# A change to a kernel

A Trainium2 kernel in raw Bass. Each change is traced through the code before it is run; then its result is given, and at the end why.

## The inputs

The reference program's inputs, by name, type and shape:

~~~text
L0_attn_x: float32 [16, 512, 256]
L0_attn_W_in: float32 [512, 256]
L0_attn_W_state: float32 [128, 256]
L0_attn_W_dt: float32 [128, 256]
L0_attn_b_dt: float32 [128]
L0_attn_A_log: float32 [128]
L0_attn_W_C: float32 [256, 128]
L0_attn_D: float32 [256]
L0_attn_W_out: float32 [256, 256]
L0_ffn_W_r: float32 [256, 256]
L0_ffn_W_k: float32 [256, 256]
L0_ffn_W_v: float32 [256, 256]
L0_ffn_mu_r: float32 [256]
L0_ffn_mu_k: float32 [256]
L0_c: float32 [16, 256]
L0_wmod: float32 [256, 1536]
~~~

## The kernel

This version passes the check below. Parts that the changes do not touch are left out, as marked.

~~~python
from contextlib import ExitStack
import numpy as np
import concourse.bass as bass
from concourse import mybir
F32 = mybir.dt.float32
F32R = mybir.dt.float32r
BF16 = mybir.dt.bfloat16
ALU = mybir.AluOpType
ACT = mybir.ActivationFunctionType
P = 128
EPS = 1e-5
RATE_EPS = 1e-4
DT_MAX = 10.0
GATE_MIN = 0.25
def before(eng, sem, count):
    if count > 0:
        eng.wait_ge(sem, count)
def adaln_block(nc, x_tok_d, x_ch_d, w_d, wmod_d, c_d, cols_d, ident_d, out_d):
    NB, T, C = x_tok_d.shape
    CH = C // P
    TT = T // P
    NS = P
    EXP_MAX = float(np.expm1(DT_MAX))
    with ExitStack() as ctx:
        def sb(name, shape, dt=F32):
            return ctx.enter_context(nc.sbuf_tensor(name, shape, dt))
        def sem(name):
            return ctx.enter_context(nc.semaphore(name))
        def sems(name, n=CH):
            return [sem(f"{name}{i}") for i in range(n)]
# ... lines 31 to 34 left out
        IN_U, DT_STATE, GATE = 0, C, C + 2 * NS
        MIX_K, MIX_R, MIX_V, OUT = 0, C, 2 * C, 3 * C
# ... lines 37 to 40 left out
        wl_hi = sb("wl_hi", [P, CH, 4 * C], F32R)
        wy_hi = sb("wy_hi", [P, C], F32R)
        wy_lo = sb("wy_lo", [P, C], F32R)
        wl_lo = sb("wl_lo", [P, CH, 4 * C], F32R)
# ... lines 45 to 58 left out
        SHIFT1, SCALE1, GATE1, SHIFT2, SCALE2, GATE2 = 0, 2, 4, 6, 8, 10
        KEY, REC = 0, 1
        x_tok = sb("x_tok", [P, 3, TT, C])
        x_ch = sb("x_ch", [P, 2, CH, T])
        x1 = sb("x1", [P, 3, CH, T])
        stats1 = sb("stats1", [P, 2, TT, 6])
        mv1 = sb("mv1", [P, 2, TT, 2])
        spread1 = sb("spread1", [P, 2, 2, TT])
        rstd1 = sb("rstd1", [P, 2, TT])
        shift1 = sb("shift1", [P, 2, TT])
        xn1 = sb("xn1", [P, TT, C])
        stats2 = sb("stats2", [P, 2, TT, 6])
        mv2 = sb("mv2", [P, 2, 5, TT])
        rstd2 = sb("rstd2", [P, 2, TT])
        xn2 = sb("xn2", [P, TT, C])
        shift2 = sb("shift2", [P, TT])
        neg_mean2 = sb("neg_mean2", [P, TT])
        h = sb("h", [P, 2, CH, T])
        h_hi = sb("h_hi", [P, CH, T], F32R)
        h_lo = sb("h_lo", [P, CH, T], F32R)
        dt = sb("dt", [P, T])
        decay = sb("decay", [P, T])
        state = sb("state", [P, T])
        state_hi = sb("state_hi", [P, T], F32R)
        state_lo = sb("state_lo", [P, T], F32R)
        silu = sb("silu", [P, CH, T])
        z = sb("z", [P, CH, T])
        z_hi = sb("z_hi", [P, CH, T], F32R)
        z_lo = sb("z_lo", [P, CH, T], F32R)
        prev = sb("prev", [P, 2, CH, T + 1])
        xk = sb("xk", [P, CH, T])
        xk_hi = sb("xk_hi", [P, CH, T], F32R)
        xk_lo = sb("xk_lo", [P, CH, T], F32R)
        xr = sb("xr", [P, CH, T])
        xr_hi = sb("xr_hi", [P, CH, T], F32R)
        xr_lo = sb("xr_lo", [P, CH, T], F32R)
        k_act = sb("k_act", [P, CH, T])
        k_hi = sb("k_hi", [P, CH, T], F32R)
        k_lo = sb("k_lo", [P, CH, T], F32R)
        r_gate = sb("r_gate", [P, CH, T])
        x2 = wmod[:].rearrange("p a b -> p (a b)")[:, 0:2 * CH * T].rearrange("p (q c t) -> p q c t", q=2, c=CH)
        WHOLE, LAST = 2, NB - 1
        slot = [ctx.enter_context(nc.psum_tensor(f"slot{i}", [P, CH, T], F32)) for i in range(4)]
        ps_front, ps_y = slot[0], slot[0]
        ps_o, ps_r = slot[1], slot[1]
        ps_n = slot[2]
        def ps_h(k):
            return slot[1] if 0 < k <= WHOLE else slot[0]
        def ps_gate(k):
            return slot[3] if k <= WHOLE else slot[2]
        def ps_x1(k):
            return (slot[2] if k == 0 else slot[3] if k < LAST else slot[0])[:].rearrange("p a b -> p (a b)").rearrange("p (t c) -> p t c", t=TT)
        def ps_v(k):
            return slot[3] if k < LAST else slot[2]
        def ps_k(k):
            return slot[2] if k < LAST else slot[0]
        s_w, s_wgate, s_wl, s_wy = sem("w_in"), sem("w_gate_in"), sem("w_late_in"), sem("w_y_in")
        s_wmod, s_wmod2, s_cols, s_c, s_id = sem("wmod_first_in"), sem("wmod_rest_in"), sem("cols_in"), sem("c_in"), sem("ident_in")
        s_xt = sems("x_tok_in", 3)
        s_xc = sems("x_ch_in", 2)
        s_out = sems("x2_out", 2)
        zeros_ok, consts_ok, csilu_ok, front_ps, front_ok = sem("zeros_ok"), sem("consts_ok"), sem("csilu_ok"), sem("front_ps"), sem("front_ok")
        mod1_ps, mod1_ok, mod_ps, mod_ok, mod_step = sem("mod1_ps"), sem("mod1_ok"), sem("mod_ps"), sem("mod_ok"), sem("mod_step")
        rate_step, rate_exp, rate_ln, rate_ok = sem("rate_step"), sem("rate_exp"), sem("rate_ln"), sem("rate_ok")
        wsplit_hi, wsplit_lo = sem("wsplit_hi"), sem("wsplit_lo")
        wl_hi_ok, wl_lo_ok, wy_hi_ok, wy_lo_ok = sem("wl_hi_ok"), sem("wl_lo_ok"), sem("wy_hi_ok"), sem("wy_lo_ok")
        mix_step, mix_ok = sem("mix_step"), sem("mix_ok")
        t1_ps, dt_ps, b_ps, g_ps, y_ps, o_ps = sem("t1_ps"), sem("dt_ps"), sem("b_ps"), sem("g_ps"), sem("y_ps"), sem("o_ps")
        t2_ps, t3_half_ps, t3_ps, k_half_ps, k_ps, r_ps, v_half_ps, v_ps = sem("t2_ps"), sem("t3_half_ps"), sem("t3_ps"), sem("k_half_ps"), sem("k_ps"), sem("r_ps"), sem("v_half_ps"), sem("v_ps")
        xn1a_ok, h0_ok, h_ok, hhi_ok, e_ok, l_ok, decay_ok = sem("xn1a_ok"), sem("h0_ok"), sem("h_ok"), sem("hhi_ok"), sem("e_ok"), sem("l_ok"), sem("decay_ok")
        shi_ok, silu_ok, tanh_ok, khi_ok, relu_ok, kact_ok = sem("shi_ok"), sem("silu_ok"), sem("tanh_ok"), sem("khi_ok"), sem("relu_ok"), sem("kact_ok")
        zhi_ok, prev_ok, xkhi_ok, xrhi_ok = sems("zhi_ok"), sems("prev_ok"), sems("xkhi_ok"), sems("xrhi_ok")
        st1_ok, mv1_ok, xn1b_ok = sem("st1_ok"), sem("mv1_ok"), sem("xn1b_ok")
        st2_ok, halves2_ok, spread2_ok, mv2_ok = sem("st2_ok"), sem("halves2_ok"), sem("spread2_ok"), sem("mv2_ok")
        xn2a_ok, xn2b_ok = sem("xn2a_ok"), sem("xn2b_ok")
        shift2_ok, half_k_ok = sem("shift2_ok"), sems("half_k_ok")
        half_relu_ok = sems("half_relu_ok")
        khi_half_ok = sems("khi_half_ok")
        clip_ok, drive_ok, state_ok, yg_ok, rv_ok = sem("clip_ok"), sem("drive_ok"), sem("state_ok"), sem("yg_ok"), sem("rv_ok")
        z_ok, x1_ok, xk_ok, xr_ok, x2_ok = sems("z_ok"), sems("x1_ok"), sems("xk_ok"), sems("xr_ok"), sems("x2_ok")
        spread1_ok, slo_ok, rstd1_ok, shift1_ok, rstd2_ok, first_ok = sem("spread1_ok"), sem("slo_ok"), sem("rstd1_ok"), sem("shift1_ok"), sem("rstd2_ok"), sem("first_ok")
        hlo_ok, zlo_ok, xklo_ok, xrlo_ok, klo_ok = sems("hlo_ok"), sems("zlo_ok"), sems("xklo_ok"), sems("xrlo_ok"), sems("klo_ok")
        def col(j):
            return cols[:, j:j + 1]
        def mod_at(j, k):
            return mod[:, j, k:k + 1]
        def live(k):
            return 0 <= k < NB
        STEPS = range(3, NB + 4)
        def split(k):
            return WHOLE <= k < LAST
        block = ctx.enter_context(nc.Block())
        @block.sync
        def _(sp):
            def load_tokens(k):
                sp.dma_start(x_tok[:, k % 3], x_tok_d[k].rearrange("(t p) c -> p t c", p=P)).then_inc(s_xt[k % 3], 16)
            def load_channels(k):
                sp.dma_start(x_ch[:, k % 2], x_ch_d[k].rearrange("(c p) t -> p c t", p=P)).then_inc(s_xc[k % 2], 16)
            load_tokens(0)
            w_early_d = w_d[:, 0:CH * 3 * C].rearrange("p (c n) -> p c n", c=CH)
            sp.dma_start(w_early[:, :, 0:GATE], w_early_d[:, :, 0:GATE]).then_inc(s_w, 16)
            wmod_cols = wmod_d.rearrange("(c p) n -> p c n", p=P)
            sp.dma_start(wmod[:, :, 0:2 * C], wmod_cols[:, :, 0:2 * C]).then_inc(s_wmod, 16)
            sp.dma_start(w_early[:, :, GATE:], w_early_d[:, :, GATE:]).then_inc(s_wgate, 16)
            load_tokens(1)
            sp.dma_start(w_y, w_d[:, CH * 7 * C:]).then_inc(s_wy, 16)
            sp.dma_start(wmod[:, :, 2 * C:], wmod_cols[:, :, 2 * C:]).then_inc(s_wmod2, 16)
            load_tokens(2)
            sp.dma_start(w_in[:, CH * 3 * C:CH * 7 * C], w_d[:, CH * 3 * C:CH * 7 * C]).then_inc(s_wl, 16)
            load_channels(0)
            load_channels(1)
            for s in range(0, NB + 4):
                a, b, d = s, s - 1, s - 3
                if live(a + 3) and live(a):
                    sp.wait_ge(xn1a_ok, a + 1)
                    sp.wait_ge(xn1b_ok, a + 1)
                    load_tokens(a + 3)
                if live(d):
                    if d < NB - 1:
                        sp.wait_ge(x2_ok[1], d + 1)
                        sp.wait_ge(x2_ok[0], d + 1)
                        sp.dma_start(out_d[d].rearrange("(c p) t -> p c t", p=P), x2[:, d % 2]).then_inc(s_out[d % 2], 16)
                    else:
                        for c in (0, 1):
                            sp.wait_ge(x2_ok[c], d + 1)
                            sp.dma_start(out_d[d, c * P:(c + 1) * P], x2[:, d % 2, c]).then_inc(s_out[d % 2], 16)
                if live(b) and live(b + 2):
                    sp.wait_ge(x1_ok[0], b + 1)
                    sp.wait_ge(x1_ok[1], b + 1)
                    load_channels(b + 2)
            sp.wait_ge(s_out[0], 16 * (NB // 2))
            sp.wait_ge(s_out[1], 16 * (NB // 2 + 1))
        @block.tensor
        def _(pe):
            def half(outs, w, at, x, c, first=False, last=False):
                for d, out in enumerate(outs):
                    ins = nc.tensor.matmul(out, w[:, c, at + d * P:at + (d + 1) * P], x[:, c, :], start=first, stop=last)
                return ins
            def to_channels(out, x, tiles=range(TT)):
                for c in range(CH):
                    for t in tiles:
                        last = nc.tensor.transpose(out[:, c, t * P:(t + 1) * P], x[:, t, c * P:(c + 1) * P], ident[:])
                return last
            def modulation(first, n, out):
                for j in range(n):
                    for c in range(CH):
                        last = nc.tensor.matmul(out[:, j * NB:(j + 1) * NB], wmod[:, c, (first + j) * P:(first + j + 1) * P],
                                                c_silu[:, c * NB:(c + 1) * NB], start=(c == 0), stop=(c == CH - 1))
                return last
            def keep_warm(out, n):
                for _ in range(n):
                    nc.tensor.matmul(out, zeros[:, 0:P], zeros[:], start=True, stop=True)
            dt_out, b_out = [ps_front[:, 0, :]], [ps_front[:, 1, :]]
            o_out = [ps_o[:, d, :] for d in range(CH)]
            r_out = [ps_r[:, d, :] for d in range(CH)]
            def v_out(k):
                return [ps_v(k)[:, d, :] for d in range(CH)]
            def first_norm(k):
                pe.wait_ge(xn1a_ok, k + 1)
                pe.wait_ge(xn1b_ok, k + 1)
                if 0 < k <= WHOLE:
                    before(pe, x1_ok[0], k - 1)
                    before(pe, x1_ok[1], k - 1)
                else:
                    before(pe, z_ok[0], k)
                    before(pe, z_ok[1], k)
                to_channels(ps_h(k), xn1).then_inc(t1_ps, 1)
            def state_out(k):
                pe.wait_ge(state_ok, k + 1)
                for i in range(CH):
                    last = nc.tensor.matmul(ps_y[:, i, :], w_y[:, i * P:(i + 1) * P], state[:], start=True, stop=True)
                last.then_inc(y_ps, 1)
            def attention_out(k, i):
                pe.wait_ge(h_ok, k + 2)
                pe.wait_ge(z_ok[i], k + 1)
                last = half(o_out, w_late, OUT, z, i, first=(i == 0), last=(i == CH - 1))
                if i == CH - 1:
                    last.then_inc(o_ps, 1)
            def front_high(k):
                for i in range(CH):
                    half(dt_out, wf_hi, 0, h_hi, i, first=(i == 0))
                    half(dt_out, wf_lo, 0, h_hi, i)
                for i in range(CH):
                    half(b_out, wf_hi, NS, h_hi, i, first=(i == 0))
                    half(b_out, wf_lo, NS, h_hi, i)
            def gate_high(k):
                g_out = [ps_gate(k)[:, d, :] for d in range(CH)]
                for i in range(CH):
                    half(g_out, wf_hi, 2 * NS, h_hi, i, first=(i == 0))
                    half(g_out, wf_lo, 2 * NS, h_hi, i)
            def gate_low(k):
                pe.wait_ge(hlo_ok[0], k)
                pe.wait_ge(hlo_ok[1], k)
                g_out = [ps_gate(k)[:, d, :] for d in range(CH)]
                half(g_out, wf_hi, 2 * NS, h_lo, 0)
                half(g_out, wf_hi, 2 * NS, h_lo, 1, last=True).then_inc(g_ps, 1)
            def front_low(k):
                pe.wait_ge(hlo_ok[0], k)
                pe.wait_ge(hlo_ok[1], k)
                half(dt_out, wf_hi, 0, h_lo, 0)
                half(dt_out, wf_hi, 0, h_lo, 1, last=True).then_inc(dt_ps, 1)
                half(b_out, wf_hi, NS, h_lo, 0)
                half(b_out, wf_hi, NS, h_lo, 1, last=True).then_inc(b_ps, 1)
# ... lines 262 to 285 left out
            pe.wait_ge(csilu_ok, 1)
            modulation(0, 4, slot[2][:, 0, :]).then_inc(mod1_ps, 1)
            pe.wait_ge(s_id, 16)
            first_norm(0)
# ... lines 290 to 305 left out
            first_norm(1)
            modulation(7, 5, slot[2][:, 1, 3 * NB:]).then_inc(mod_ps, 1)
            pe.wait_ge(s_wl, 16)
            attention_out(0, 0)
# ... lines 310 to 333 left out
            for s in STEPS:
                a, b, c, d = s, s - 1, s - 2, s - 3
                if d == LAST:
# ... lines 337 to 339 left out
                    for j in range(CH):
                        for i in range(CH):
                            pe.wait_ge(xk_ok[i], d + 1)
                            last = half([k_out[j]], w_late, MIX_K + j * P, xk, i, first=(i == 0), last=(i == CH - 1))
                        last.then_inc(k_half_ps if j == 0 else k_ps, 1)
                    pe.wait_ge(klo_ok[0], d)
                    half(v_out(d - 1), wl_hi, MIX_V, k_lo, 0)
                    pe.wait_ge(klo_ok[1], d)
                    half(v_out(d - 1), wl_hi, MIX_V, k_lo, 1, last=True).then_inc(v_ps, 1)
                elif live(d):
                    if d == 0:
# ... lines 351 to 366 left out
                if split(c):
                    pe.wait_ge(zlo_ok[1], c - WHOLE + 1)
                    half(o_out, wl_hi, OUT, z_lo, 1, last=True).then_inc(o_ps, 1)
                if live(b) and b > WHOLE:
                    pe.wait_ge(hhi_ok, b)
# ... lines 372 to 381 left out
                if live(d) and d < LAST:
                    pe.wait_ge(xklo_ok[1], d + 1)
                    half(k_out, wl_hi, MIX_K, xk_lo, 1, last=True).then_inc(k_ps, 1)
                if live(b) and b > WHOLE:
                    pe.wait_ge(hlo_ok[0], b)
# ... lines 387 to 391 left out
                if live(d):
                    pe.wait_ge(xrhi_ok[0], d + 1)
                    if not live(c):
                        pe.wait_ge(tanh_ok, d)
                    half(r_out, wl_hi, MIX_R, xr_hi, 0, first=True)
                    half(r_out, wl_lo, MIX_R, xr_hi, 0)
# ... lines 398 to 412 left out
                if live(b):
                    if split(b):
# ... lines 415 to 417 left out
                        for i in range(CH):
                            nc.tensor.matmul(ps_y[:, i, :], wy_hi[:, i * P:(i + 1) * P], state_hi[:], start=True, stop=False)
                            nc.tensor.matmul(ps_y[:, i, :], wy_lo[:, i * P:(i + 1) * P], state_hi[:], start=False, stop=False)
                    else:
                        state_out(b)
                if split(b):
                    pe.wait_ge(slo_ok, b - WHOLE + 1)
                    for i in range(CH):
                        last = nc.tensor.matmul(ps_y[:, i, :], wy_hi[:, i * P:(i + 1) * P], state_lo[:], start=False, stop=True)
                    last.then_inc(y_ps, 1)
                if live(c) and c < LAST:
                    pe.wait_ge(xn2a_ok, c + 1)
                    if live(b):
                        pe.wait_ge(silu_ok, b + 1)
                        if b == WHOLE:
                            pe.wait_ge(relu_ok, d + 1)
                    else:
                        pe.wait_ge(relu_ok, d + 1)
                    to_channels(ps_n, xn2, range(0, TT // 2))
                if live(d):
                    pe.wait_ge(xrlo_ok[1], d + 1)
                    half(r_out, wl_hi, MIX_R, xr_lo, 1, last=True).then_inc(r_ps, 1)
                if live(c) and c < LAST:
                    pe.wait_ge(xn2b_ok, c + 1)
                    to_channels(ps_n, xn2, range(TT // 2, TT)).then_inc(t3_ps, 1)
                if d == LAST:
                    for done in xr_ok:
                        pe.wait_ge(done, d + 1)
                    for j in range(CH):
                        for i in range(CH):
                            pe.wait_ge(khi_half_ok[i], 1)
                            half([v_out(d)[j]], wl_hi, MIX_V + j * P, k_hi, i, first=(i == 0))
                            half([v_out(d)[j]], wl_lo, MIX_V + j * P, k_hi, i)
                        for i in range(CH):
                            pe.wait_ge(klo_ok[i], d + 1)
                            last = half([v_out(d)[j]], wl_hi, MIX_V + j * P, k_lo, i, last=(i == CH - 1))
                        last.then_inc(v_half_ps if j == 0 else v_ps, 1)
                elif live(d):
                    pe.wait_ge(khi_ok, d + 1)
                    if c == LAST:
                        pe.wait_ge(x2_ok[0], d)
                        pe.wait_ge(x2_ok[1], d)
                    for i in range(CH):
                        half(v_out(d), wl_hi, MIX_V, k_hi, i, first=(i == 0))
                        half(v_out(d), wl_lo, MIX_V, k_hi, i)
                        if c == LAST and i == 0:
                            pe.wait_ge(relu_ok, d + 1)
                            pe.wait_ge(xn2a_ok, c + 1)
                            pe.wait_ge(xn2b_ok, c + 1)
                            for j in range(CH):
                                for t in range(TT):
                                    last = nc.tensor.transpose(ps_n[:, j, t * P:(t + 1) * P], xn2[:, t, j * P:(j + 1) * P], ident[:])
                                last.then_inc(t3_half_ps if j == 0 else t3_ps, 1)
                if live(a):
                    first_norm(a)
                if live(d) and d < LAST - 1:
                    pe.wait_ge(klo_ok[0], d + 1)
                    half(v_out(d), wl_hi, MIX_V, k_lo, 0)
                if live(b):
                    before(pe, tanh_ok, d + 1 if live(d) else 0)
                    if split(b):
                        if b == WHOLE:
# ... lines 480 to 486 left out
                if live(d) and d < LAST - 1:
                    pe.wait_ge(klo_ok[1], d + 1)
                    half(v_out(d), wl_hi, MIX_V, k_lo, 1, last=True).then_inc(v_ps, 1)
                if split(b):
                    pe.wait_ge(zhi_ok[1], b - WHOLE + 1)
# ... lines 492 to 497 left out
        def _(act):
# ... lines 499 to 504 left out
            act.wait_ge(rate_step, 2)
            nc.scalar.activation(rate[:, 1:2], rate[:, 0:1], ACT.Exp, scale=-1.0).then_inc(rate_exp, 1)
            act.wait_ge(rate_exp, 1)
            nc.scalar.activation(rate[:, 2:3], rate[:, 1:2], ACT.Ln, bias=1.0).then_inc(rate_ln, 1)
            def gate(k):
                act.wait_ge(r_ps, k + 1)
                before(act, rv_ok, k)
                nc.scalar.activation(r_gate[:], ps_r[:], ACT.Tanh, scale=0.5).then_inc(tanh_ok, 1)
            def ln1_apply(k):
                act.wait_ge(shift1_ok, k + 1)
                before(act, t1_ps, k)
                for t in range(TT // 2):
                    last = nc.scalar.activation(xn1[:, t, :], x_tok[:, k % 3, t, :], ACT.Identity,
                                                bias=shift1[:, k % 2, t:t + 1], scale=rstd1[:, k % 2, t:t + 1])
                last.then_inc(xn1a_ok, 1)
            def previous(mix, i, k):
                return nc.scalar.activation(prev[:, mix, i, 1:T + 1], ps_n[:, i, :], ACT.Identity,
                                            bias=mod_at(SHIFT2 + i, k), scale=mix_prev[:, mix, i, k:k + 1])
            def modulated(k, i):
                return nc.scalar.activation(h[:, k % 2, i, :], ps_h(k)[:, i, :], ACT.Identity, bias=mod_at(SHIFT1 + i, k), scale=mod_at(SCALE1 + i, k))
            def rounded_h(k):
                act.wait_ge(h_ok, k + 1)
                before(act, g_ps, k if k > 1 else 0)
                nc.scalar.copy(h_hi[:], h[:, k % 2]).then_inc(hhi_ok, 1)
            def exponential(k):
                act.wait_ge(dt_ps, k + 1)
                nc.scalar.activation(dt[:], ps_front[:, 0, :], ACT.Exp, bias=col(B_DT)).then_inc(e_ok, 1)
            def decays(k):
                act.wait_ge(clip_ok, k + 1)
                nc.scalar.activation(dt[:], dt[:], ACT.Ln, bias=1.0).then_inc(l_ok, 1)
                act.wait_ge(l_ok, k + 1)
                before(act, state_ok, k)
                if k == 0:
                    act.wait_ge(rate_ok, 1)
                nc.scalar.activation(decay[:], dt[:], ACT.Exp, scale=rate[:, 0:1]).then_inc(decay_ok, 1)
            def rounded_xk(k, i):
                act.wait_ge(xk_ok[i], k + 1)
                if i == 0:
                    before(act, k_ps, k)
                nc.scalar.copy(xk_hi[:, i], xk[:, i]).then_inc(xkhi_ok[i], 1)
            def gate_silu(k):
                act.wait_ge(g_ps, k + 1)
                before(act, yg_ok, k)
                nc.scalar.activation(silu[:], ps_gate(k)[:], ACT.Silu).then_inc(silu_ok, 1)
# ... lines 549 to 559 left out
            for at in (MIX_K, MIX_R):
                nc.scalar.copy(wl_hi[:, :, at:at + C], w_late[:, :, at:at + C]).then_inc(wl_hi_ok, 1)
            act.wait_ge(t1_ps, 2)
            modulated(1, 0)
# ... lines 564 to 570 left out
            for at in (MIX_V, OUT):
                nc.scalar.copy(wl_hi[:, :, at:at + C], w_late[:, :, at:at + C]).then_inc(wl_hi_ok, 1)
            act.wait_ge(s_wy, 16)
            nc.scalar.copy(wy_hi[:], w_y).then_inc(wy_hi_ok, 1)
# ... lines 575 to 593 left out
            for s in STEPS:
# ... lines 595 to 637 left out
                if live(d):
                    if d < LAST:
                        act.wait_ge(relu_ok, d + 1)
                    else:
                        act.wait_ge(klo_ok[0], d)
                        act.wait_ge(klo_ok[1], d)
                    before(act, v_ps, d)
                    if d < LAST:
                        nc.scalar.activation(k_hi[:], k_act[:], ACT.Square).then_inc(khi_ok, 1)
                    else:
                        for i in range(CH):
                            act.wait_ge(k_half_ps if i == 0 else k_ps, 1 if i == 0 else d + 1)
                            nc.scalar.activation(k_act[:, i], ps_k(d)[:, i], ACT.Relu).then_inc(half_relu_ok[i], 1)
                            act.wait_ge(half_relu_ok[i], 1)
                            nc.scalar.activation(k_hi[:, i], k_act[:, i], ACT.Square).then_inc(khi_half_ok[i], 1)
                            nc.scalar.activation(k_act[:, i], k_act[:, i], ACT.Square).then_inc(half_k_ok[i], 1)
                if live(b):
                    if b > WHOLE:
                        gate_silu(b)
                if c == LAST:
                    act.wait_ge(shift2_ok, 1)
                    act.wait_ge(t3_ps, c)
                    for t in range(TT // 2, TT):
                        last = nc.scalar.activation(xn2[:, t, :], ps_x1(c)[:, t, :], ACT.Identity, bias=shift2[:, t:t + 1], scale=rstd2[:, c % 2, t:t + 1])
                    last.then_inc(xn2b_ok, 1)
                if live(d) and d < LAST:
                    nc.scalar.activation(k_act[:], k_act[:], ACT.Square).then_inc(kact_ok, 1)
                if live(d) and c < LAST or d == LAST:
                    gate(d)
                if live(c) and c < LAST:
                    act.wait_ge(t3_ps, c + 1)
                    before(act, xk_ok[0], c)
                    previous(KEY, 0, c)
                    before(act, xr_ok[0], c)
                    previous(REC, 0, c).then_inc(prev_ok[0], 1)
                if split(b):
                    act.wait_ge(z_ok[0], b + 1)
                    before(act, o_ps, b)
                    nc.scalar.copy(z_hi[:, 0], z[:, 0]).then_inc(zhi_ok[0], 1)
                if live(c) and c < LAST:
                    before(act, xr_ok[1], c)
                    previous(REC, 1, c)
                    before(act, xk_ok[1], c)
                    previous(KEY, 1, c).then_inc(prev_ok[1], 1)
                if c == LAST:
                    act.wait_ge(t3_half_ps, 1)
                    act.wait_ge(xk_ok[0], c)
                    previous(KEY, 0, c).then_inc(prev_ok[0], 1)
# ... lines 686 to 696 left out
        def _(dve):
            def chained(sem_, ins, steps=[0]):
                steps[0] += 1
                ins.then_inc(sem_, 1)
                dve.wait_ge(sem_, steps[0])
            def statistics(x, st, st_ok):
                for t in range(TT):
                    last = nc.vector.bn_stats(st[:, t, :], x[:, t, :])
                last.then_inc(st_ok, 1)
            def mean_variance(st, mv, st_ok, halves_ok, spread_ok, mv_ok, k):
                dve.wait_ge(st_ok, k + 1)
                nc.vector.tensor_tensor(mv[:, 2, :], st[:, :, 1], st[:, :, 4], ALU.subtract)
                nc.vector.scalar_tensor_tensor(mv[:, 3, :], st[:, :, 2], EPS * C, st[:, :, 5], ALU.add, ALU.add).then_inc(halves_ok, 1)
                dve.wait_ge(halves_ok, k + 1)
                nc.vector.scalar_tensor_tensor(mv[:, 0, :], mv[:, 2, :], -0.5, st[:, :, 1], ALU.mult, ALU.add)
                if k == LAST:
                    nc.vector.scalar_tensor_tensor(neg_mean2[:], mv[:, 2, :], 0.5, st[:, :, 1], ALU.mult, ALU.subtract)
                nc.vector.scalar_tensor_tensor(mv[:, 4, :], mv[:, 2, :], 0.25, mv[:, 2, :], ALU.mult, ALU.mult).then_inc(spread_ok, 1)
                dve.wait_ge(spread_ok, k + 1)
                nc.vector.scalar_tensor_tensor(mv[:, 1, :], mv[:, 3, :], 1.0 / C, mv[:, 4, :], ALU.mult, ALU.add).then_inc(mv_ok, 1)
            def ln1_stats(k):
                dve.wait_ge(s_xt[k % 3], 16 * (k // 3 + 1))
                statistics(x_tok[:, k % 3], stats1[:, k % 2], st1_ok)
            def ln1_mean_variance(k):
                before(dve, shift1_ok, k - 1)
                dve.wait_ge(st1_ok, k + 1)
                for t in range(TT):
                    last = nc.vector.bn_aggr(mv1[:, k % 2, t, :], stats1[:, k % 2, t, :])
                last.then_inc(mv1_ok, 1)
            def ln1_apply(k):
                dve.wait_ge(shift1_ok, k + 1)
                before(dve, t1_ps, k)
                for t in range(TT // 2, TT):
                    last = nc.vector.tensor_scalar(xn1[:, t, :], x_tok[:, k % 3, t, :], rstd1[:, k % 2, t:t + 1], shift1[:, k % 2, t:t + 1], ALU.mult, ALU.add)
                last.then_inc(xn1b_ok, 1)
            def ln2_apply(k, tiles, done):
                for t in tiles:
                    last = nc.vector.tensor_scalar(xn2[:, t, :], ps_x1(k)[:, t, :], mv2[:, k % 2, 0, t:t + 1], rstd2[:, k % 2, t:t + 1], ALU.subtract, ALU.mult)
                last.then_inc(done, 1)
            def rest_of_modulation():
# ... lines 737 to 743 left out
                nc.vector.scalar_tensor_tensor(mod[:, GATE1:GATE1 + CH, :], gate_sgn[:, 0:CH], -1.0, gate_abs[:, 0:CH], ALU.add, ALU.mult)
                nc.vector.scalar_tensor_tensor(mod[:, GATE2:GATE2 + CH, :], gate_sgn[:, 6:6 + CH], -1.0, gate_abs[:, 6:6 + CH], ALU.add, ALU.mult).then_inc(mod_ok, 1)
                for mix, mu in ((KEY, MU_K), (REC, MU_R)):
                    for i in range(CH):
# ... lines 748 to 751 left out
                last.then_inc(mix_ok, 1)
            def residual(k, i):
                nc.vector.scalar_tensor_tensor(x2[:, k % 2, i], ps_v(k)[:, i], mod_at(GATE2 + i, k), x1[:, k % 3, i, :], ALU.mult, ALU.add).then_inc(x2_ok[i], 1)
            def after_attention(k):
                dve.wait_ge(o_ps, k + 1)
                dve.wait_ge(s_xc[k % 2], 16 * (k // 2 + 1))
                for i in (1, 0):
                    before(dve, x2_ok[i], k - 2)
                    nc.vector.scalar_tensor_tensor(x1[:, k % 3, i, :], ps_o[:, i, :], mod_at(GATE1 + i, k), x_ch[:, k % 2, i, :], ALU.mult, ALU.add).then_inc(x1_ok[i], 1)
            def mixed(x, mix, i, k, done):
                nc.vector.scalar_tensor_tensor(x[:, i, :], ps_n[:, i, :], mix_now[:, mix, i, k:k + 1], prev[:, mix, i, 0:T], ALU.mult, ALU.add).then_inc(done, 1)
            def clipped(k):
                dve.wait_ge(e_ok, k + 1)
                nc.vector.tensor_scalar(dt[:], dt[:], EXP_MAX, None, ALU.min).then_inc(clip_ok, 1)
            def driven(k):
                dve.wait_ge(decay_ok, k + 1)
                dve.wait_ge(b_ps, k + 1)
                nc.vector.scalar_tensor_tensor(ps_front[:, 1, :], decay[:], 1.0, ps_front[:, 1, :], ALU.subtract, ALU.mult).then_inc(drive_ok, 1)
            def scanned(k):
                dve.wait_ge(drive_ok, k + 1)
                if split(k - 1):
                    dve.wait_ge(slo_ok, k - WHOLE)
                else:
                    before(dve, y_ps, k)
                nc.vector.tensor_tensor_scan(state[:], decay[:], ps_front[:, 1, :], 0.0, ALU.mult, ALU.subtract).then_inc(state_ok, 1)
            def gated(k):
                dve.wait_ge(y_ps, k + 1)
                dve.wait_ge(silu_ok, k + 1)
                nc.vector.tensor_tensor(ps_y[:], silu[:], ps_y[:], ALU.mult).then_inc(yg_ok, 1)
                dve.wait_ge(yg_ok, k + 1)
                dve.wait_ge(h_ok, k + 1)
                for i in range(CH):
                    if split(k - 1):
                        dve.wait_ge(zlo_ok[i], k - WHOLE)
                    else:
                        before(dve, o_ps, k)
                    nc.vector.scalar_tensor_tensor(z[:, i, :], h[:, k % 2, i, :], col(D0 + i), ps_y[:, i, :], ALU.mult, ALU.add).then_inc(z_ok[i], 1)
            def after_transpose(k):
                dve.wait_ge(t2_ps, k + 1)
                statistics(ps_x1(k), stats2[:, k % 2], st2_ok)
                before(dve, rstd2_ok, k - 1)
                mean_variance(stats2[:, k % 2], mv2[:, k % 2], st2_ok, halves2_ok, spread2_ok, mv2_ok, k)
            def normalised(k):
                dve.wait_ge(rstd2_ok, k + 1)
                before(dve, t3_ps, k)
                ln2_apply(k, range(0, TT // 2), xn2a_ok)
                if k < LAST:
                    ln2_apply(k, range(TT // 2, TT), xn2b_ok)
            def mixing(k, i):
                if i == 0:
                    dve.wait_ge(first_ok, k + 1)
                dve.wait_ge(prev_ok[i], k + 1)
                for x, mix, done, low in ((xk, KEY, xk_ok, xklo_ok), (xr, REC, xr_ok, xrlo_ok))[::1 if i == 0 else -1]:
                    before(dve, low[i], k)
                    mixed(x, mix, i, k, done[i])
            def mixing_last(k):
                dve.wait_ge(first_ok, k + 1)
                for n, (x, mix, done, low) in enumerate(((xk, KEY, xk_ok, xklo_ok), (xr, REC, xr_ok, xrlo_ok))):
                    for i in range(CH):
                        dve.wait_ge(prev_ok[i], k + 1 + n)
                        dve.wait_ge(low[i], k)
                        mixed(x, mix, i, k, done[i])
# ... lines 814 to 816 left out
            dve.wait_ge(s_cols, 16)
            nc.vector.tensor_scalar(rate[:, 1:2], col(A_LOG), -1.0, None, ALU.mult).then_inc(rate_step, 1)
            dve.wait_ge(rate_step, 1)
            nc.vector.tensor_tensor(rate[:, 0:1], rate[:, 1:2], col(A_LOG), ALU.max).then_inc(rate_step, 1)
            ln1_apply(0)
            dve.wait_ge(front_ps, 1)
            nc.vector.tensor_copy(w_front[:], slot[1][:, :, 0:2 * NS]).then_inc(front_ok, 1)
            dve.wait_ge(mod1_ps, 1)
            chained(mod_step, nc.vector.tensor_copy(mod[:, 0:4, :], slot[2][:, 0, 0:4 * NB].rearrange("p (j b) -> p j b", b=NB)))
            nc.vector.tensor_scalar(mod[:, 2:4, :], mod[:, 2:4, :], 1.0, None, ALU.add).then_inc(mod1_ok, 1)
            dve.wait_ge(front_ok, 1)
            nc.vector.tensor_copy(wf_hi[:, :, 0:2 * NS], w_front[:])
# ... lines 829 to 833 left out
            dve.wait_ge(rate_ln, 1)
            nc.vector.tensor_scalar(rate[:, 0:1], col(A_LOG), 0.0, RATE_EPS, ALU.max, ALU.add).then_inc(rate_step, 1)
            dve.wait_ge(rate_step, 3)
            nc.vector.tensor_tensor(rate[:, 0:1], rate[:, 0:1], rate[:, 2:3], ALU.add).then_inc(rate_step, 1)
            dve.wait_ge(rate_step, 4)
            nc.vector.tensor_scalar(rate[:, 0:1], rate[:, 0:1], -1.0, None, ALU.mult).then_inc(rate_ok, 1)
            ln1_stats(1)
            clipped(0)
# ... lines 842 to 872 left out
            for s in STEPS:
                a, b, c, d = s, s - 1, s - 2, s - 3
                if live(b) and b > WHOLE:
                    scanned(b)
                if live(c):
                    normalised(c)
                if live(b):
                    gated(b)
                if live(c) and c < LAST:
                    mixing(c, 0)
                    mixing(c, 1)
                if c == LAST:
                    mixing_last(c)
                if live(a + 2):
                    ln1_stats(a + 2)
                if d == LAST:
                    for i in (1,):
                        dve.wait_ge(half_k_ok[i], 1)
                        dve.wait_ge(khi_half_ok[i], 1)
                        dve.wait_ge(v_ps, d)
                        nc.vector.tensor_tensor(k_lo[:, i], k_act[:, i], k_hi[:, i].bitcast(F32), ALU.subtract).then_inc(klo_ok[i], 1)
                    dve.wait_ge(tanh_ok, d + 1)
                    dve.wait_ge(s_out[d % 2], 16 * (d // 2))
                    for i, v_done in ((0, v_half_ps), (1, v_ps)):
                        dve.wait_ge(v_done, 1 if i == 0 else d + 1)
                        nc.vector.scalar_tensor_tensor(ps_v(d)[:, i], r_gate[:, i], 1.0, ps_v(d)[:, i], ALU.add, ALU.mult).then_inc(rv_ok, 1)
                        dve.wait_ge(rv_ok, d + 1 + i)
                        residual(d, i)
                elif live(d):
                    dve.wait_ge(v_ps, d + 1)
                    dve.wait_ge(tanh_ok, d + 1)
                    nc.vector.scalar_tensor_tensor(ps_v(d)[:], r_gate[:], 1.0, ps_v(d)[:], ALU.add, ALU.mult).then_inc(rv_ok, 1)
                if live(a + 2):
                    ln1_mean_variance(a + 2)
                if b == LAST:
                    after_attention(b)
                if live(d) and d < LAST:
                    dve.wait_ge(rv_ok, d + 1)
                    before(dve, s_out[d % 2], 16 * (d // 2))
                    for i in range(CH):
                        residual(d, i)
                if live(b) and b < LAST:
                    after_attention(b)
                if live(a + 1):
                    ln1_apply(a + 1)
                if live(a):
# ... lines 919 to 921 left out
                if live(a):
                    driven(a)
        @block.gpsimd
        def _(pool):
            def low_part(lo, x, hi, there, used, done, k):
                pool.wait_ge(there, k + 1)
                before(pool, used, k)
                nc.gpsimd.tensor_tensor(lo, x, hi.bitcast(F32), ALU.subtract).then_inc(done, 1)
            def ln1_scale(k):
                pool.wait_ge(mv1_ok, k + 1)
                before(pool, xn1a_ok, k - 1)
                before(pool, xn1b_ok, k - 1)
                nc.gpsimd.tensor_scalar(spread1[:, k % 2, 0, :], mv1[:, k % 2, :, 0], -1.0, None, ALU.mult)
                nc.gpsimd.tensor_scalar(spread1[:, k % 2, 1, :], mv1[:, k % 2, :, 1], EPS, None, ALU.add).then_inc(spread1_ok, 1)
                pool.wait_ge(spread1_ok, k + 1)
                nc.gpsimd.tensor_tensor(rstd1[:, k % 2], spread1[:, k % 2, 1, :], half_neg[:], ALU.pow).then_inc(rstd1_ok, 1)
                pool.wait_ge(rstd1_ok, k + 1)
                nc.gpsimd.tensor_tensor(shift1[:, k % 2], spread1[:, k % 2, 0, :], rstd1[:, k % 2], ALU.mult).then_inc(shift1_ok, 1)
            def weight_low_part(n, at):
                pool.wait_ge(wl_hi_ok, n)
                nc.gpsimd.tensor_tensor(wl_lo[:, :, at:at + C], w_late[:, :, at:at + C], wl_hi[:, :, at:at + C].bitcast(F32), ALU.subtract).then_inc(wl_lo_ok, 1)
            nc.gpsimd.memset(zeros[:], 0.0).then_inc(zeros_ok, 1)
            pool.wait_ge(consts_ok, 1)
            def second_scale(k):
                pool.wait_ge(mv2_ok, k + 1)
                before(pool, xn2a_ok, k - 1)
                before(pool, xn2b_ok, k - 1)
                nc.gpsimd.tensor_tensor(rstd2[:, k % 2], mv2[:, k % 2, 1, :], half_neg[:], ALU.pow).then_inc(rstd2_ok, 1)
                if k == LAST:
                    pool.wait_ge(rstd2_ok, k + 1)
                    nc.gpsimd.tensor_tensor(shift2[:], neg_mean2[:], rstd2[:, k % 2], ALU.mult).then_inc(shift2_ok, 1)
                if k == 0:
                    pool.wait_ge(mix_ok, 1)
                for x_done in (*xk_ok, *xr_ok):
                    before(pool, x_done, k)
                nc.gpsimd.tensor_copy(prev[:, :, :, 0], mix_first[:, :, :, k]).then_inc(first_ok, 1)
            def low_state(k):
                pool.wait_ge(shi_ok, k - WHOLE + 1)
                pool.wait_ge(y_ps, k)
                nc.gpsimd.tensor_tensor(state_lo[:], state[:], state_hi[:].bitcast(F32), ALU.subtract).then_inc(slo_ok, 1)
            def low_h(k):
                for i in range(CH):
                    pool.wait_ge(hhi_ok, k)
                    pool.wait_ge(g_ps, k)
                    nc.gpsimd.tensor_tensor(h_lo[:, i], h[:, k % 2, i], h_hi[:, i].bitcast(F32), ALU.subtract).then_inc(hlo_ok[i], 1)
            ln1_scale(0)
            ln1_scale(1)
# ... lines 969 to 975 left out
            weight_low_part(4, OUT)
            pool.wait_ge(wy_hi_ok, 1)
            nc.gpsimd.tensor_tensor(wy_lo[:], w_y, wy_hi[:].bitcast(F32), ALU.subtract).then_inc(wy_lo_ok, 1)
            for s in STEPS:
                a, b, c, d = s, s - 1, s - 2, s - 3
# ... lines 981 to 985 left out
                if live(d):
                    low_part(xr_lo[:, 0], xr[:, 0], xr_hi[:, 0], xrhi_ok[0], r_ps, xrlo_ok[0], d)
                if b == WHOLE:
                    low_state(b)
                if c == LAST:
                    low_part(xr_lo[:, 1], xr[:, 1], xr_hi[:, 1], xrhi_ok[1], r_ps, xrlo_ok[1], d)
                if live(c):
                    second_scale(c)
                if live(d) and c != LAST:
                    low_part(xr_lo[:, 1], xr[:, 1], xr_hi[:, 1], xrhi_ok[1], r_ps, xrlo_ok[1], d)
                if split(b) and b > WHOLE:
                    low_state(b)
                if live(a + 1):
                    ln1_scale(a + 1)
                if d == LAST:
                    pool.wait_ge(half_k_ok[0], 1)
                    pool.wait_ge(khi_half_ok[0], 1)
                    pool.wait_ge(v_ps, d)
                    nc.gpsimd.tensor_tensor(k_lo[:, 0], k_act[:, 0], k_hi[:, 0].bitcast(F32), ALU.subtract).then_inc(klo_ok[0], 1)
                elif live(d):
                    for i in range(CH):
                        low_part(k_lo[:, i], k_act[:, i], k_hi[:, i], kact_ok, v_ps, klo_ok[i], d)
                if split(b):
                    for i in range(CH):
                        pool.wait_ge(zhi_ok[i], b - WHOLE + 1)
                        pool.wait_ge(o_ps, b)
                        nc.gpsimd.tensor_tensor(z_lo[:, i], z[:, i], z_hi[:, i].bitcast(F32), ALU.subtract).then_inc(zlo_ok[i], 1)
def kernel(**inputs):
    import concourse.bacc as bacc
    from concourse.bass_utils import run_bass_kernel_spmd
    a = {name.replace("L0_", "").replace("attn_", "").replace("ffn_", ""): np.asarray(v) for name, v in inputs.items()}
    C = a["x"].shape[2]
    def halves(w):
        return w.reshape(-1, P, w.shape[1]).transpose(1, 0, 2).reshape(P, -1)
    x = np.ascontiguousarray(a["x"])
    arrays = {
        "x_tok": x,
        "x_ch": np.ascontiguousarray(x.transpose(0, 2, 1)),
        "weights": np.ascontiguousarray(np.concatenate([
            halves(np.concatenate([a["W_in"][:C], a["W_dt"].T, a["W_state"].T, a["W_in"][C:].T], axis=1)),
            halves(np.concatenate([a["W_k"].T, a["W_r"].T, a["W_v"].T, a["W_out"].T], axis=1)),
# ... lines 1027 to 1036 left out
    aps = [nc.dram_tensor(name, v.shape, F32, kind="ExternalInput").ap() for name, v in arrays.items()]
    out = nc.dram_tensor("x2_out", arrays["x_ch_in"].shape, F32, kind="ExternalOutput").ap()
# ... lines 1039 to 1042 left out
~~~

## The check

Each version is built for the chip and then run in the instruction-level simulator with its race detector on. The run must end, and the outputs must be finite and agree with the reference within bounds. A version can fail by a data race, a semaphore race, a deadlock, NaN or inf, wrong values, a read of memory that it has not written, or a refusal by the build. The simulator fills memory that was never written with NaN and refuses most reads of bytes that still belong to an earlier tile.

## Change 1, to the kernel above

~~~diff
--- before.py
+++ after.py
@@ -83,6 +83,8 @@
         state_lo = sb("state_lo", [P, T], F32R)
         silu = sb("silu", [P, CH, T])
         z = sb("z", [P, CH, T])
+        rv = sb("rv", [P, T])
+        r_last = sb("r_last", [P, CH, T])
         z_hi = sb("z_hi", [P, CH, T], F32R)
         z_lo = sb("z_lo", [P, CH, T], F32R)
         prev = sb("prev", [P, 2, CH, T + 1])
@@ -112,6 +114,8 @@
             return slot[3] if k < LAST else slot[2]
         def ps_k(k):
             return slot[2] if k < LAST else slot[0]
+        quarter = [slice(0, T // 2), slice(T // 2, T)]
+        v_end = [slot[2][:, 1, 0:T // 2], slot[1][:, 1, T // 2:]]
         s_w, s_wgate, s_wl, s_wy = sem("w_in"), sem("w_gate_in"), sem("w_late_in"), sem("w_y_in")
         s_wmod, s_wmod2, s_cols, s_c, s_id = sem("wmod_first_in"), sem("wmod_rest_in"), sem("cols_in"), sem("c_in"), sem("ident_in")
         s_xt = sems("x_tok_in", 3)
@@ -127,6 +131,7 @@
         t2_ps, t3_half_ps, t3_ps, k_half_ps, k_ps, r_ps, v_half_ps, v_ps = sem("t2_ps"), sem("t3_half_ps"), sem("t3_ps"), sem("k_half_ps"), sem("k_ps"), sem("r_ps"), sem("v_half_ps"), sem("v_ps")
         xn1a_ok, h0_ok, h_ok, hhi_ok, e_ok, l_ok, decay_ok = sem("xn1a_ok"), sem("h0_ok"), sem("h_ok"), sem("hhi_ok"), sem("e_ok"), sem("l_ok"), sem("decay_ok")
         shi_ok, silu_ok, tanh_ok, khi_ok, relu_ok, kact_ok = sem("shi_ok"), sem("silu_ok"), sem("tanh_ok"), sem("khi_ok"), sem("relu_ok"), sem("kact_ok")
+        scaled_ok = sem("scaled_ok")
         zhi_ok, prev_ok, xkhi_ok, xrhi_ok = sems("zhi_ok"), sems("prev_ok"), sems("xkhi_ok"), sems("xrhi_ok")
         st1_ok, mv1_ok, xn1b_ok = sem("st1_ok"), sem("mv1_ok"), sem("xn1b_ok")
         st2_ok, halves2_ok, spread2_ok, mv2_ok = sem("st2_ok"), sem("halves2_ok"), sem("spread2_ok"), sem("mv2_ok")
@@ -179,15 +184,18 @@
                         sp.wait_ge(x2_ok[0], d + 1)
                         sp.dma_start(out_d[d].rearrange("(c p) t -> p c t", p=P), x2[:, d % 2]).then_inc(s_out[d % 2], 16)
                     else:
-                        for c in (0, 1):
-                            sp.wait_ge(x2_ok[c], d + 1)
-                            sp.dma_start(out_d[d, c * P:(c + 1) * P], x2[:, d % 2, c]).then_inc(s_out[d % 2], 16)
+                        sp.wait_ge(x2_ok[1], d + 1)
+                        sp.dma_start(out_d[d, P:, quarter[0]], x2[:, d % 2, 1, quarter[0]]).then_inc(s_out[d % 2], 16)
+                        sp.wait_ge(x2_ok[0], d + 1)
+                        sp.dma_start(out_d[d, :P], x2[:, d % 2, 0]).then_inc(s_out[d % 2], 16)
+                        sp.wait_ge(x2_ok[1], d + 2)
+                        sp.dma_start(out_d[d, P:, quarter[1]], x2[:, d % 2, 1, quarter[1]]).then_inc(s_out[d % 2], 16)
                 if live(b) and live(b + 2):
                     sp.wait_ge(x1_ok[0], b + 1)
                     sp.wait_ge(x1_ok[1], b + 1)
                     load_channels(b + 2)
             sp.wait_ge(s_out[0], 16 * (NB // 2))
-            sp.wait_ge(s_out[1], 16 * (NB // 2 + 1))
+            sp.wait_ge(s_out[1], 16 * (NB // 2 + 2))
         @block.tensor
         def _(pe):
             def half(outs, w, at, x, c, first=False, last=False):
@@ -443,7 +451,7 @@
                 if d == LAST:
                     for done in xr_ok:
                         pe.wait_ge(done, d + 1)
-                    for j in range(CH):
+                    for j in (0,):
                         for i in range(CH):
                             pe.wait_ge(khi_half_ok[i], 1)
                             half([v_out(d)[j]], wl_hi, MIX_V + j * P, k_hi, i, first=(i == 0))
@@ -451,7 +459,17 @@
                         for i in range(CH):
                             pe.wait_ge(klo_ok[i], d + 1)
                             last = half([v_out(d)[j]], wl_hi, MIX_V + j * P, k_lo, i, last=(i == CH - 1))
-                        last.then_inc(v_half_ps if j == 0 else v_ps, 1)
+                        last.then_inc(v_half_ps, 1)
+                    pe.wait_ge(x2_ok[0], d)
+                    pe.wait_ge(x2_ok[1], d)
+                    for q in range(2):
+                        at = MIX_V + P
+                        for i in range(CH):
+                            nc.tensor.matmul(v_end[q], wl_hi[:, i, at:at + P], k_hi[:, i, quarter[q]], start=(i == 0), stop=False)
+                            nc.tensor.matmul(v_end[q], wl_lo[:, i, at:at + P], k_hi[:, i, quarter[q]], start=False, stop=False)
+                        for i in range(CH):
+                            last = nc.tensor.matmul(v_end[q], wl_hi[:, i, at:at + P], k_lo[:, i, quarter[q]], start=False, stop=(i == CH - 1))
+                        last.then_inc(v_ps, 1)
                 elif live(d):
                     pe.wait_ge(khi_ok, d + 1)
                     if c == LAST:
@@ -662,8 +680,15 @@
                     last.then_inc(xn2b_ok, 1)
                 if live(d) and d < LAST:
                     nc.scalar.activation(k_act[:], k_act[:], ACT.Square).then_inc(kact_ok, 1)
-                if live(d) and c < LAST or d == LAST:
+                if live(d) and c < LAST:
                     gate(d)
+                if d == LAST:
+                    act.wait_ge(r_ps, d + 1)
+                    before(act, rv_ok, d)
+                    for i in range(CH):
+                        nc.scalar.activation(r_gate[:, i], ps_r[:, i], ACT.Tanh, scale=0.5).then_inc(tanh_ok, 1)
+                        act.wait_ge(tanh_ok, d + 1 + i)
+                        nc.scalar.activation(r_last[:, i], r_gate[:, i], ACT.Identity, bias=mod_at(GATE2 + i, d), scale=mod_at(GATE2 + i, d)).then_inc(scaled_ok, 1)
                 if live(c) and c < LAST:
                     act.wait_ge(t3_ps, c + 1)
                     before(act, xk_ok[0], c)
@@ -891,13 +916,16 @@
                         dve.wait_ge(khi_half_ok[i], 1)
                         dve.wait_ge(v_ps, d)
                         nc.vector.tensor_tensor(k_lo[:, i], k_act[:, i], k_hi[:, i].bitcast(F32), ALU.subtract).then_inc(klo_ok[i], 1)
-                    dve.wait_ge(tanh_ok, d + 1)
+                    dve.wait_ge(scaled_ok, 1)
                     dve.wait_ge(s_out[d % 2], 16 * (d // 2))
-                    for i, v_done in ((0, v_half_ps), (1, v_ps)):
-                        dve.wait_ge(v_done, 1 if i == 0 else d + 1)
-                        nc.vector.scalar_tensor_tensor(ps_v(d)[:, i], r_gate[:, i], 1.0, ps_v(d)[:, i], ALU.add, ALU.mult).then_inc(rv_ok, 1)
-                        dve.wait_ge(rv_ok, d + 1 + i)
-                        residual(d, i)
+                    dve.wait_ge(v_half_ps, 1)
+                    nc.vector.tensor_tensor(rv[:], r_last[:, 0], ps_v(d)[:, 0], ALU.mult).then_inc(rv_ok, 1)
+                    dve.wait_ge(scaled_ok, 2)
+                    for q in range(2):
+                        dve.wait_ge(v_ps, d + 1 + q)
+                        nc.vector.tensor_tensor(v_end[q], r_last[:, 1, quarter[q]], v_end[q], ALU.mult).then_inc(rv_ok, 1)
+                        dve.wait_ge(rv_ok, d + 2 + q)
+                        nc.vector.tensor_tensor(x2[:, d % 2, 1, quarter[q]], x1[:, d % 3, 1, quarter[q]], v_end[q], ALU.add).then_inc(x2_ok[1], 1)
                 elif live(d):
                     dve.wait_ge(v_ps, d + 1)
                     dve.wait_ge(tanh_ok, d + 1)
@@ -1005,6 +1033,10 @@
                 elif live(d):
                     for i in range(CH):
                         low_part(k_lo[:, i], k_act[:, i], k_hi[:, i], kact_ok, v_ps, klo_ok[i], d)
+                if d == LAST:
+                    pool.wait_ge(rv_ok, d + 1)
+                    pool.wait_ge(s_out[d % 2], 16 * (d // 2))
+                    nc.gpsimd.tensor_tensor(x2[:, d % 2, 0], rv[:], x1[:, d % 3, 0, :], ALU.add).then_inc(x2_ok[0], 1)
                 if split(b):
                     for i in range(CH):
                         pool.wait_ge(zhi_ok[i], b - WHOLE + 1)
~~~

### Trace

1. The hunks in order.
 - SBUF: new `rv` `[P, T]` and `r_last` `[P, CH, T]`, both F32.
 - Names: `quarter` cuts T in two; `v_end` is `slot[2][:, 1, 0:T // 2]` and `slot[1][:, 1, T // 2:]`.
 - Semaphore: new `scaled_ok`.
 - SP: the last store becomes three DMAs on `s_out[d % 2]`; the final wait rises from `NB // 2 + 1` to `NB // 2 + 2`.
 - PE at `d == LAST`: j=0 stays in `v_out(d)[0]`; j=1 is done in two column halves into `v_end[q]`, each with a `v_ps` increment, after waits on `x2_ok[0]` and `x2_ok[1]` at d.
 - ACT at `d == LAST`: tanh in halves (`tanh_ok`), then Identity into `r_last` (`scaled_ok`).
 - DVE at `d == LAST`: a product into `rv`, then per q a product in place in `v_end[q]` and an add into `x2`.
 - Pool at `d == LAST`: adds `rv` and `x1` into `x2[:, d % 2, 0]`, raising `x2_ok[0]`.

2. Store counts. Take NB = 8 to keep the counts small (the inputs give 16), so LAST = 7 and d % 2 = 1. The ordinary odd batches 1, 3, 5 give 48; three last stores give 96. The final wait is 16 * (4 + 2) = 96. `s_out[0]` gets batches 0, 2, 4, 6 = 64 = 16 * 4. Both counts close. The three DMAs share a semaphore, which the Trainium skill on DMA warns about for intermediate counts; the only wait above 48 is for the whole sum, so no partial count is trusted.

3. Can the waits `16 * (d // 2)` = 48 on DVE and Pool be met by a last store? The first last store needs `x2_ok[1]` at 8, which DVE raises after its own wait for 48. So 48 was complete beforehand, and Pool's wait cannot be satisfied by a substitute.

4. Gate counts on ACT. `gate(d)` in this branch now runs only with `c < LAST`; at d = 7, c = 8, so only the new branch runs. After gates 0..6 `tanh_ok` is 7. The new halves raise it to 8 and 9, with waits `d + 1 + i` = 8 and 9. Each tanh is complete before Identity reads it. `r_gate` is overwritten after `rv_ok` at 7, the DVE product of batch 6. The gate call for c == LAST falls in lines left out, untouched by the diff.

5. The arithmetic. `r_last` = GATE2 * tanh + GATE2 = GATE2 * (1 + tanh). The former value was ((tanh + 1) * v) * GATE2 + x1. The new one is `r_last * v + x1`, the same up to rounding. Output rows `P:` with `quarter[0]`, rows `:P`, and rows `P:` with `quarter[1]` tile the last batch's output completely.

6. `rv_ok` counts. It is 7 before the last batch; `rv` makes 8, q=0 makes 9, q=1 makes 10. DVE waits `d + 2 + q` = 9 and 10. Pool waits 8, which is the write of `rv`. Pool reads `rv`, written under that name by DVE just before, and `x1[:, 1, 0]`, written earlier on DVE in `after_attention(7)` and read by mixing long before. `x2_ok[0]` was raised 7 times by DVE before `rv_ok` reached 8, so the change of incrementing engine is ordered.

7. `v_ps` counts. Batches 0..6 give 7; q=0 gives 8, q=1 gives 9. DVE waits `d + 1 + q` = 8 and 9. Its `k_lo` wait for `v_ps` at 7 is met by batch 6. `x2_ok[1]` becomes 8 and 9, matching SP's waits `d + 1` and `d + 2`. No wait cycle appears: DVE raises `klo_ok[1]` before it waits for `scaled_ok`.

8. Operands. Each DVE product has one PSUM input and one SBUF input, within the Trainium skill's PSUM limit of one tensor input. Pool touches only SBUF. The new SBUF is 3T fp32 elements per partition; the total cannot be formed from the printed lines.

9. Who used `v_end[0]` before? `slot[2]` held `ps_n` for batch 7, read by ACT's `previous` and DVE's `mixing_last`. PE waits both `xr_ok` at 8, after the final `mixed` reads, and the matmuls on `xk_ok` are earlier. `prev_ok` orders the ACT reads before those. This half is covered.

10. Who used `v_end[1]` before? It lies in `slot[1]`, and `ps_o, ps_r = slot[1], slot[1]`. At d = 7 the recurrent gate's product is written by `half(r_out, ...)` with `r_ps` at 8. ACT then reads it in `activation(r_gate[:, i], ps_r[:, i], ACT.Tanh, scale=0.5)`. For i = 1 this covers `slot[1][:, 1, :]`, including columns T//2 onward.
 Question: does PE wait for that read before q=1, whose first matmul has `start=True` on those columns?

11. PE's waits between raising `r_ps` to 8 and q=1 are `xr_ok` at 8, `khi_half_ok[0]` and `[1]` at 1, `klo_ok[0]` and `[1]` at 8, and `x2_ok[0]` and `[1]` at 7. Each is followed to its source.
 - `xr_ok`: DVE `mixing_last`, before the gate product exists.
 - `khi_half_ok[i]`: ACT's Square loop, which stands before the tanh loop in ACT's program.
 - `klo_ok[0]`: Pool, after `half_k_ok[0]` and `khi_half_ok[0]`, `v_ps` at 7; again ACT's Square loop.
 - `klo_ok[1]`: DVE, after `half_k_ok[1]`, the last instruction of the Square loop; DVE's `scaled_ok` wait comes only after this increment.
 - `x2_ok` at 7: residuals of batch 6, which need `tanh_ok` at 7 only.
 None requires `tanh_ok` at 9 or `scaled_ok` at 2. No PE wait on either is printed in the last step after `r_ps`; the earlier `pe.wait_ge(tanh_ok, d)` is 7.

12. Could another chain help? PE reads nothing that ACT writes after `half_k_ok[1]`, and DVE's `v_end` products depend on PE, not the reverse. Thus ACT's read of `ps_r[:, 1]` and PE's write to `v_end[1]` are unordered. In the former code all of v for LAST went to `slot[2]`, so `slot[1]` was not rewritten after that tanh. PE has only the j=0 and q=0 matmuls as a delay, and delay is no ordering. The Trainium skill on PSUM also says a TensorE write beside a ScalarE read in one bank and quadrant is a collision, and here even the bytes coincide.

13. The reader of the other half: DVE's product on `v_end[0]` is in `slot[2]` while PE writes `slot[1]`, after the j=0 product of `slot[2][:, 0]` is finished under `v_half_ps`. PE's q=0 write and DVE's read of `ps_v(d)[:, 0]` use different channels; with T = 512, suggested by four slots of two channels filling PSUM, those are different banks. Nothing is needed from this for the verdict.

14. Weighing: counts, stores, arithmetic and operands close. The missing order between the second tanh's read of `slot[1][:, 1, T//2:]` and the q=1 matmul is absent on every schedule. The forecast is a data race in PSUM reported at the last batch; whether wrong values follow too depends on the timing.

Verdict before the run: it fails with a data race (chance of passing: 7 in 100).

### Result

The version failed with a data race.

~~~text
PsumBankConflict: PSUM bank conflict (core 0): PE WRITE(slot1) and the earlier Activation READ(slot1) both use PSUM bank 3, partitions 0-31, and nothing orders them: the earlier instruction is Activation instruction #390 and engine PE is only synchronized with Activation instructions through #387.
Prior Instruction I-3422 : ACT Activation out=[dt.float32@r_gate_set+512:[[1024, 128], [1, 512]]] in=[dt.float32@slot1_set+512:[[1024, 128], [1, 512]], 0, 0.5, 0] func=ActivationFunctionType.Tanh  update:S[tanh_ok]++1
Current Instruction I-2441 :  PE Matmult out=[dt.float32@slot1_set+768:[[1024, 128], [1, 256]]] in=[dt.float32r@k_hi_set+256:[[1024, 128], [1, 256]], dt.float32r@wl_hi_set+640:[[2048, 128], [1, 128]]] start_tensor_calc=True stop_tensor_calc=False tile_size=(128, 128) tile_position=(0, 0) 
~~~

## Trying a fix

Steps 10 to 12 found it: Activation #390 is the `Tanh` for i = 1 reading `slot1` from offset 512, the PE write at 768 is `v_end[1]`, and #387 is the last instruction before the tanh loop, known through `half_k_ok[1]`. PE must wait for `tanh_ok` at `d + 2` before q = 1.

~~~diff
--- before.py
+++ after.py
@@ -465,4 +465,6 @@
                     for q in range(2):
                         at = MIX_V + P
+                        if q == 1:
+                            pe.wait_ge(tanh_ok, d + 2)
                         for i in range(CH):
                             nc.tensor.matmul(v_end[q], wl_hi[:, i, at:at + P], k_hi[:, i, quarter[q]], start=(i == 0), stop=False)
~~~

With d = LAST the wait asks for `d + 2`, which only the second tanh of the last batch completes, so its read of bank 3 precedes the q = 1 write. That tanh needs `r_ps` at `d + 1` and `rv_ok` at `d`, both independent of q = 1, so no cycle is added. The q = 0 matmuls stay ahead of the wait. The remaining risk is a second fault hidden until now, mainly around the Pool store half or the shared `s_out` counts; those orders close on recount. Chance of passing: 89 in 100.

The patched version passed the check.

The run confirms that the wait for `tanh_ok` at `d + 2` closes the conflict and adds no deadlock in the simulator; the patched version was not run on a chip. It cures the fault with no more order than sharing `slot[1]` needs. It gives up the overlap of the q = 1 matmuls with the second tanh. On the printed lines `slot[3]`, last read by the residuals of batch LAST - 1, would need no such wait, since PE already waits for `x2_ok` at `d`. No hunk was tested alone.

## Why change 1 failed

The rule is that a TensorE write and a ScalarE read may not meet in one PSUM bank and quadrant, so a semaphore has to order them. The message applies it, and step 12 takes it from the Trainium skill on PSUM. Before the change the last v lay wholly in `slot[2]`, so `slot[1]` was not rewritten after that tanh. On a chip (not run) nothing orders the pair; if they overlap, the skill gives a collision error and wrong reads.

The trace in hindsight. The forecast was right, and steps 10 to 12 decided it. Step 6 is false in "read by mixing long before": `mixed` reads `ps_n` and `prev`, never `x1`. Its point about Pool's operands stands without that. Step 13 took T = 512 as a guess; the access patterns of the message confirm it. The trace counted with NB = 8; the inputs give 16, so LAST is 15, and the counts close in the same way. The trace named no second fault, and the patched version's pass showed none; it supports the closed counts in the simulator. Step 4 left the c == LAST gate call to unprinted lines.

To carry over. When a change places a matmul result in a PSUM bank that another product used, list the last read or write of that bank and quadrant on every other engine, and follow the waits before the new write back to see that they put it after each of those accesses.
